# A change to a kernel

A Trainium2 kernel in raw Bass. Each change is traced through the code before it is run; then its result is given, and at the end why.

## The inputs

From the reference program:

~~~python
kernel_name = 'mk_seq_postln_d1_jaxref_r4_87d275'
~~~

The reference program's inputs, by name, type and shape:

~~~text
L0_attn_u: float32 [2, 2048, 512]
L0_attn_W_in: float32 [2184, 512]
L0_attn_conv_w: float32 [1152, 4]
L0_attn_conv_b: float32 [1152]
L0_attn_dt_bias: float32 [8]
L0_attn_A_log: float32 [8]
L0_attn_D: float32 [8]
L0_attn_norm_w: float32 [1024]
L0_attn_W_out: float32 [512, 1024]
L0_ffn_W_up: float32 [2048, 512]
L0_ffn_W_gate: float32 [2048, 512]
L0_ffn_W_down: float32 [512, 2048]
~~~

## The kernel

This version passes the check below. Parts that the changes do not touch are left out, as marked.

~~~python
from contextlib import ExitStack
import concourse.bass as bass
from concourse import mybir
F32 = mybir.dt.float32
F16 = mybir.dt.float16
ALU = mybir.AluOpType
ACT = mybir.ActivationFunctionType
AX = mybir.AxisListType
P = 128
D = 512
NB = 8
T = 512
C = T // P
H = 8
N = 64
KD = D // P
# ... lines 17 to 19 left out
COL_DT = COL_CB + 2 * N
WCOL = COL_DT + H
FW = KF * D
QW = FW // NB // 2
SU = 16.0
SW = 64.0
SY = 64.0
SX = 64.0
INV = 1.0 / (SU * SW)
XS = SY / (2.0 * SU * SW)
EPS = 1e-5
EPS_Q = 1e-8
ULP = 2.0 ** -23
BIG = 3
TILES = 2 * H + 1
SLOTS = 10
# ... lines 36 to 43 stand in the diff
    eng.wait_ge(sem, value)
def wait_apart(eng, sem, value, passed):
    wait(eng, sem, value)
    if not isinstance(value, int):
        eng.sem_inc(passed, 1)
def is_at(t, value):
    return isinstance(t, int) and t == value
def tile_bank(n, j):
    if is_at(n, 0):
        return j % BIG, j // BIG
# ... lines 54 to 59 stand in the diff
    return 2 * h + 1 if h < CB_AT else TILES - 1
def tile_column(j):
    return j * P if j < 2 * CB_AT else COL_CB if j == 2 * CB_AT else (j - 1) * P
def conv_weights(i):
    return i if i < CB_AT else H if i == CB_AT else CB_AT
def silu_count(n, i):
    return n * 10 + (i + 1 if i < CB_AT else i + 2)
def chunk_bank(n, c):
    g = 2 * TILES + c - (TILES if is_at(n, NB - 1) else 0)
    return g % BIG, n * 7 + g // BIG
def chunk_count(n, c):
    return n * 21 + (2 * TILES + c + 1 - (TILES if is_at(n, NB - 1) else 0))
def build(nc, a, out):
    with ExitStack() as ctx:
        keep = {
            "cum_dram": nc.dram_tensor("cum_dram", [2, C, H, P], F32, kind="Internal").ap(),
            "tern_dram": nc.dram_tensor("tern_dram", [3, NB, P, 2 * QW], F16, kind="Internal").ap(),
            "x1_dram": nc.dram_tensor("x1_dram", [NB, C, P, D], F32, kind="Internal").ap(),
            "weights": ctx.enter_context(nc.sbuf_tensor("weights", [P, 2 * KD * WCOL], F16)),
            "ident": ctx.enter_context(nc.sbuf_tensor("ident", [P, P], F32)),
            "ffn_scale": ctx.enter_context(nc.sbuf_tensor("ffn_scale", [P, 3], F32)),
            "exponent": ctx.enter_context(nc.sbuf_tensor("exponent", [P, C], F32)),
            "conv_buf": ctx.enter_context(nc.sbuf_tensor("conv_buf", [P, 2 * (4 + T) + 2 * T], F32)),
            "xin_in": ctx.enter_context(nc.semaphore("xin_in")),
            "tern_in": [ctx.enter_context(nc.semaphore(f"tern_in{w}")) for w in range(3)],
        }
        keep["passed"] = {e: ctx.enter_context(nc.semaphore(f"passed_{e}")) for e in ("sp", "pe", "pool", "dve")}
        stage_a(nc, a, keep)
        stage_b(nc, keep, out)
def stage_a(nc, a, keep):
    cum_dram, tern_dram, x1_dram = keep["cum_dram"], keep["tern_dram"], keep["x1_dram"]
    weights, ident, ffn_scale, exponent = keep["weights"], keep["ident"], keep["ffn_scale"], keep["exponent"]
    passed = keep["passed"]
    with ExitStack() as ctx:
        def sb(name, shape, dt=F32):
            return ctx.enter_context(nc.sbuf_tensor(name, shape, dt))
        def sem(name):
            return ctx.enter_context(nc.semaphore(name))
        def bank(name):
            return ctx.enter_context(nc.psum_tensor(name, [P, 512], F32))
        w_in = weights[:, :].rearrange("p (s k e) -> p s k e", s=2, k=KD)
        w_out = sb("w_out", [P, 2, H, D], F16)
# ... lines 102 to 109 left out
        a_log = sb("a_log", [P, H])
        a_pos = sb("a_pos", [P, H])
# ... lines 112 to 114 left out
        norm_s = sb("norm_s", [P, H])
        raw = sb("raw", [P, 2, 2048])
        y_hi, y_lo = (raw[:, k, :].bitcast(F16).rearrange("p (h t) -> p h t", h=H) for k in range(2))
        raw_q = sb("raw_q", [P, 2, QW])
        abs_sum = sb("abs_sum", [P, 3, 4])
# ... lines 120 to 125 left out
        u_raw = conv_buf[:, 0:KD * T]
        pre = conv_buf[:, 0:2 * (4 + T)].rearrange("p (b t) -> p b t", b=2)
        acc = conv_buf[:, 2 * (4 + T):].rearrange("p (b t) -> p b t", b=2)
        u_hi = sb("u_hi", [P, KD * T], F16)
        u_lo = sb("u_lo", [P, KD * T], F16)
# ... lines 131 to 139 left out
        cum_b = sb("cum_b", [P, H, C, P])
# ... lines 141 to 158 left out
        u_tok = sb("u_tok", [P, 2, D])
        res = sb("res", [P, 2, D])
# ... lines 161 to 163 left out
        rstd = sb("rstd", [P, 2])
        ms = sb("ms", [P, C])
        rms = sb("rms", [P, C])
        ring = [bank(f"ring{k}") for k in range(BIG)]
        p_turn, p_st, p_y, p_misc, p_ssq = (bank(x) for x in ("p_turn", "p_st", "p_y", "p_misc", "p_ssq"))
        consts_in = sem("consts_in")
        raw_in = [sem(f"raw_in{k}") for k in range(2)]
        rawq_in = [sem(f"rawq_in{k}") for k in range(2)]
        u_in = sem("u_in")
        utok_in = [sem(f"utok_in{k}") for k in range(2)]
        cumt_out = sem("cumt_out")
        cumb_in = [sem(f"cumb_in{h}") for h in range(H)]
        x1_out = [sem(f"x1_out{k}") for k in range(2)]
        tern_out = [sem(f"tern_out{k}") for k in range(2)]
        made = sem("made")
        consts_ok = sem("consts_ok")
# ... lines 180 to 186 stand in the diff
        tneg_ok = sem("tneg_ok")
        tern_ok = sem("tern_ok")
        u_hi_ok = sem("u_hi_ok")
        u_lo_ok = sem("u_lo_ok")
        big_full = sem("big_full")
        big_free = [sem(f"big_free{k}") for k in range(BIG)]
        halo_ok = sem("halo_ok")
        tap_ok = sem("tap_ok")
        th_ok = sem("th_ok")
        silu_ok = sem("silu_ok")
        thz_ok = sem("thz_ok")
        misc_full = sem("misc_full")
        misc_free = sem("misc_free")
        dt_v = sem("dt_v")
        dt_a = sem("dt_a")
        cum_ok = sem("cum_ok")
# ... lines 203 to 216 left out
        yg_ok = sem("yg_ok")
        yhi_ok = sem("yhi_ok")
        ylo_ok = sem("ylo_ok")
        sq_ok = sem("sq_ok")
        sqsum_ok = sem("sqsum_ok")
        ssq_full = sem("ssq_full")
        ms_ok = sem("ms_ok")
        rms_ok = sem("rms_ok")
        stat_ok = sem("stat_ok")
        mv_ok = sem("mv_ok")
        var_ok = sem("var_ok")
        rstd_ok = sem("rstd_ok")
        x1_ok = sem("x1_ok")
        def raw_piece(m):
            if m < N_IN:
                c0, w = PIECES[m]
# ... lines 233 to 241 stand in the diff
            return raw_in[m % 2], 16 * (m // 2 + 1)
        def run_steps(eng, step):
            step(0, 0)
            with eng.Fori(0, (NB - 2) // 2) as i:
                step(i * 2 + 1, 1)
                step(i * 2 + 2, 0)
            step(NB - 1, 1)
            step(NB, 0)
        block = ctx.enter_context(nc.Block())
        @block.sync
# ... lines 252 to 262 stand in the diff
                wait_apart(sp, misc_free, n * 3 + 2, passed["sp"])
                sp.dma_start(cum_dram[par].rearrange("c h p -> (c h) p"), cum_t[:, :]).then_inc(cumt_out, 16)
                sp.wait_ge(cumt_out, n * 16 + 16)
            def load_cum(n, par, h):
                wait_apart(sp, seg_ok, n * H + (h + 1 - H), passed["sp"])
                wait_apart(sp, grow_ok, n * H + (h + 1 - H), passed["sp"])
                src = cum_dram[par, :, h, :].rearrange("(o c) p -> o c p", o=1).broadcast_to([P, C, P])
                sp.dma_start(cum_b[:, h, :, :], src).then_inc(cumb_in[h], 16)
            def store_x1(n, c):
                wait_apart(sp, x1_ok, n * C + (c + 1), passed["sp"])
                sp.dma_start(x1_dram[n, c], res[:, c % 2, :]).then_inc(x1_out[c % 2], 16)
            def load_utok(n, c):
                wait_apart(sp, stat_ok, n * C + (c - 1), passed["sp"])
# ... lines 276 to 292 stand in the diff
                        wait_apart(sp, silu_ok, t * 10 + 10, passed["sp"])
                        sp.dma_start(u_raw, a["u_t"][t + 1]).then_inc(u_in, 16)
                    if s == 0 and not is_at(t, 0):
                        load_utok(t - 1, 2)
                        load_utok(t - 1, 3)
                        store_x1(t - 1, 0)
                        store_x1(t - 1, 1)
                    if s == 1 and not is_at(t, 0):
                        store_x1(t - 1, 2)
                        store_x1(t - 1, 3)
                    if is_at(t, NB):
                        continue
                    if s == 2:
                        load_utok(t, 0)
                        load_utok(t, 1)
                    if s <= 5:
                        wait_apart(sp, tern_ok, t * 6 + (s - 1), passed["sp"])
                        sp.dma_start(raw_q[:, s % 2, :],
                                     a["w_ffn"][s // 2, t, :, (s % 2) * QW:(s % 2 + 1) * QW]).then_inc(rawq_in[s % 2], 16)
                    if 3 <= s <= 8:
                        k = s - 3
                        wait_apart(sp, tern_ok, t * 6 + (k + 1), passed["sp"])
                        sp.dma_start(tern_dram[k // 2, t, :, (k % 2) * QW:(k % 2 + 1) * QW],
                                     tern[:, k % 2, :]).then_inc(tern_out[k % 2], 16)
                    if is_at(t, NB - 1):
                        if s == 9:
                            sp.wait_ge(silu_ok, NB * 10)
                            sp.dma_start(conv_buf[:, 0:C * D].rearrange("p (c d) -> p c d", c=C),
# ... lines 321 to 339 left out
        def _(pe):
            def dt_proj(n):
                pe.wait_ge(u_lo_ok, n + 1)
                if is_at(n, 0):
                    pe.wait_ge(w_lo_ok, 1)
                wait(pe, misc_free, n * 3)
                for c in range(C):
                    i = 0
                    for us, ws in ((u_hi, 0), (u_lo, 0), (u_hi, 1)):
                        for k in range(KD):
                            mm = pe.matmul(p_misc[:, c * H:(c + 1) * H], us[:, k * T + c * P:k * T + (c + 1) * P],
                                           w_in[:, ws, k, COL_DT:COL_DT + H], start=(i == 0), stop=(i == 3 * KD - 1))
# ... lines 352 to 360 left out
                pe.transpose(p_misc[0:C * H, 0:P], cum[:, par, :, :].rearrange("p c h -> p (c h)"),
                             ident[:, :]).then_inc(misc_full, 1)
            def tile(n, j):
                b, used = tile_bank(n, j)
                wait(pe, big_free[b], used)
                col = tile_column(j)
                if is_at(n, 0) and col % 512 == 0 and col < COL_CB:
                    pe.wait_ge(w_lo_ok, col // 512 + 2)
                i = 0
                for k in range(KD):
                    for us, ws in ((u_hi, 0), (u_lo, 0), (u_hi, 1)):
                        mm = pe.matmul(ring[b][:, :], w_in[:, ws, k, col:col + P], us[:, k * T:(k + 1) * T],
                                       start=(i == 0), stop=(i == 3 * KD - 1))
                        i += 1
                mm.then_inc(big_full, 1)
            def chunk_out(n, c):
# ... lines 377 to 387 stand in the diff
                        i += 1
                mm.then_inc(big_full, 1)
            def cb(t):
                pe.wait_ge(silu_ok, t * 10 + 10)
                pe.wait_ge(misc_free, t * 3 + 2)
                for c in range(C):
                    mm = pe.matmul(p_misc[:, c * P:(c + 1) * P], b_ch[:, c * P:(c + 1) * P],
                                   c_ch[:, c * P:(c + 1) * P], start=True, stop=True)
                mm.then_inc(misc_full, 1)
            def turn_b(t):
                wait_apart(pe, turn_free, t * 9, passed["pe"])
                for c in range(C):
                    mm = pe.transpose(p_turn[:, c * N:(c + 1) * N], b_ch[:, c * P:(c + 1) * P], ident[0:N, 0:N])
                mm.then_inc(turn_full, 1)
            def turn_x(t, h):
                pe.wait_ge(turn_free, t * 9 + (h + 1))
# ... lines 404 to 459 left out
                        tile(t + 1, tile_of_conv(s - 2 if s < 9 else QC - 1))
                        tile(t + 1, tile_of_z(s - 2))
                    if s == 8 and more:
                        tile(t + 1, tile_of_conv(CB_AT))
                    if s == 5 and more:
                        cum_proj(t + 1)
                    if s == 6 and more:
                        cum_turn(t + 1, 1 - par)
                    if s < H:
                        states(t, s)
                    if 1 <= s <= H:
                        outputs(t, s - 1)
                    if s < H - 1:
                        turn_x(t, s + 1)
            run_steps(pe, step)
        @block.scalar
# ... lines 476 to 498 stand in the diff
                    act.wait_ge(big_full, tile_count(n - 1, TILES - 1))
                act.activation(u_hi[:, :], u_raw, ACT.Copy, scale=SU).then_inc(u_hi_ok, 1)
            def conv_in(n, par, i):
                j = tile_of_conv(i)
                q = conv_weights(i)
                b, used = tile_bank(n, j)
                v = n * QC + i
                buf = (par + i) % 2
                act.wait_ge(big_full, tile_count(n, j))
                wait(act, tap_ok, v * 3 - 3)
                wait(act, silu_ok, silu_count(n, i - 2))
                act.activation(pre[:, buf, 3:3 + T], ring[b][:, :], ACT.Copy, scale=INV)
                act.activation(acc[:, buf, :], ring[b][:, :], ACT.Identity, bias=tap_bias[:, q:q + 1],
                               scale=tap3[:, q:q + 1]).then_inc(big_free[b], 1)
            def conv_tanh(n, par, i):
# ... lines 514 to 516 left out
                act.activation(th[:, buf, :], acc[:, buf, :], ACT.Tanh,
                               scale=1.0 if i == CB_AT else 1.0 / XS).then_inc(th_ok, 1)
            def z_tanh(n, h):
                b, _ = tile_bank(n, tile_of_z(h))
# ... lines 521 to 524 left out
                act.activation(thz[:, h % 2, :], ring[b][:, :], ACT.Tanh, scale=0.5 * INV).then_inc(thz_ok, 1)
            def dt_exp(n):
                act.wait_ge(dt_v, n * DT_V + 2)
                act.activation(dt_e[:, :, :], dt_n[:, :, :], ACT.Exp).then_inc(dt_a, 1)
# ... lines 529 to 531 left out
            def decay(n, par):
                act.wait_ge(misc_free, n * 3 + 1)
                act.activation(dec[:, par, :, :], darg[:, :, :], ACT.Exp).then_inc(dec_ok, 1)
            def exps(t, par, h):
# ... lines 536 to 538 left out
                wait(act, y_full, t * H + (h - 1))
                for c in range(C):
                    ins = act.activation(seg[:, h % 2, c, :], cum_b[:, h, c, :], ACT.Relu,
                                         bias=cum[:, par, c, h:h + 1], scale=-1.0)
                ins.then_inc(seg_ok, 1)
                act.activation(grow[:, h % 2, :, :], cum_b[0:N, h, :, :], ACT.Exp).then_inc(grow_ok, 1)
                act.wait_ge(seg_ok, t * H + (h + 1))
                act.activation(seg[:, h % 2, :, :], seg[:, h % 2, :, :], ACT.Exp, scale=-1.0).then_inc(e_ok, 1)
            def gated(t, h):
                act.wait_ge(yg_ok, t * H + (h + 1))
                if h == 0 and not is_at(t, 0):
                    act.wait_ge(big_full, chunk_count(t - 1, C - 1))
                act.activation(y_hi[:, h, :], yg[:, :], ACT.Copy).then_inc(yhi_ok, 1)
                if h == 0:
                    wait(act, ssq_full, t)
                    act.activation(sq_sum[:, :], yg[:, :], ACT.Square, scale=1.0 / SY).then_inc(sq_ok, 1)
# ... lines 555 to 565 stand in the diff
            act.wait_ge(consts_ok, 7)
            done = 0
            for h in range(H):
                if h == CB_AT:
                    conv_in(0, 0, CB_AT)
                    conv_tanh(0, 0, CB_AT)
                i = h if h < CB_AT else QC - 1
                conv_in(0, 0, i)
                z_tanh(0, h)
                conv_tanh(0, 0, i)
                if h == 0:
                    w_hi(3)
# ... lines 578 to 587 stand in the diff
            while done < N_ABS:
                abs_piece(done)
                done += 1
            def step(t, par):
                if is_at(t, NB):
                    return
                more = not is_at(t, NB - 1)
                for s in range(SLOTS):
                    if s == 3 and more:
                        dt_exp(t + 1)
                    if s == 4 and more:
                        dt_ln(t + 1)
                    if s == 6 and more:
                        decay(t + 1, 1 - par)
                    if s < H:
                        exps(t, par, s)
# ... lines 604 to 607 left out
                    if s == 0 and more:
                        split_u(t + 1)
                    if s == 9 and more:
                        conv_tanh(t + 1, 1 - par, CB_AT)
                        conv_in(t + 1, 1 - par, QC - 1)
                    if s >= 2 and more:
                        z_tanh(t + 1, s - 2)
                        conv_tanh(t + 1, 1 - par, s - 2 if s < 9 else QC - 1)
            run_steps(act, step)
        @block.gpsimd
        def _(pool):
            pool.memset(ident[:, :], 0.0).then_inc(made, 1)
            pool.memset(tri[:, :], 1.0).then_inc(made, 1)
            pool.wait_ge(made, 2)
            pool.affine_select(out=ident[:, :], in_=ident[:, :], compare_op=ALU.not_equal, fill=1.0, base=0,
                               pattern=[[-1, P]], channel_multiplier=1).then_inc(made, 1)
            pool.affine_select(out=tri[:, :], in_=tri[:, :], compare_op=ALU.is_ge, fill=0.0, base=0,
                               pattern=[[1, P]], channel_multiplier=-1).then_inc(made, 1)
            pool.memset(exponent[:, :], -0.5).then_inc(made, 1)
            pool.memset(c_dec[:, :, :, :], 0.0).then_inc(made, 1)
# ... lines 628 to 633 stand in the diff
            def norm_root(n, c):
                pool.wait_ge(var_ok, n * C + (c + 1))
                pool.tensor_tensor(rstd[:, c % 2:c % 2 + 1], var_e[:, c % 2:c % 2 + 1], exponent[:, 0:1],
                                   ALU.pow).then_inc(rstd_ok, 1)
            def b_decay(t, par, h):
                if h == 0:
                    pool.wait_ge(turn_free, t * 9 + 1)
                    pool.wait_ge(dec_ok, t + 1)
                wait(pool, st_full, t * H + (h - 1))
                pool.tensor_tensor(b_dec[:, h % 2, :, :], b_tok[:, :, :],
                                   dec[:, par, :, h:h + 1].broadcast_to([P, C, N]), ALU.mult).then_inc(bdec_ok, 1)
            def state0(t, par, h):
                wait_apart(pool, y_full, t * H + (h - 1), passed["pool"])
                pool.tensor_copy(st[0:N, h % 2, 0, :], carry[:, par, h, :]).then_inc(st0_ok, 1)
            def c_decay(t, h):
                pool.wait_ge(grow_ok, t * H + (h + 1))
                pool.tensor_tensor(c_dec[0:N, h % 2, :, :], grow[:, h % 2, :, :],
                                   c_ch[:, :].rearrange("n (c p) -> n c p", c=C), ALU.mult).then_inc(cdec_ok, 1)
            def gate(t, h):
                pool.wait_ge(y_ok, t * H + (h + 1))
                wait(pool, ylo_ok, t * H + h)
                wait(pool, sq_ok, t * H + h)
                pool.tensor_tensor(yg[:, :], y_ch[:, :], z_ch[:, h, :], ALU.mult).then_inc(yg_ok, 1)
            def y_low(t, h):
                wait_apart(pool, yhi_ok, t * H + (h + 1), passed["pool"])
                pool.tensor_tensor(y_lo[:, h, :], yg[:, :], y_hi[:, h, :], ALU.subtract).then_inc(ylo_ok, 1)
            def add_squares(t, h):
                pool.wait_ge(sq_ok, t * H + (h + 1))
                wait(pool, sqsum_ok, t * (H - 1) + (h - 1))
                pool.tensor_tensor(sq_sum[:, :], sq_sum[:, :], sq[:, :], ALU.add).then_inc(sqsum_ok, 1)
# ... lines 664 to 667 left out
                    if s < H and not is_at(t, NB):
                        b_decay(t, par, s)
                    if s >= 2 and not is_at(t, NB):
                        gate(t, s - 2)
                    if s < H and not is_at(t, NB):
                        state0(t, par, s)
                        c_decay(t, s)
                    if s >= 2 and not is_at(t, NB):
                        y_low(t, s - 2)
                    if s >= 3 and not is_at(t, NB):
                        add_squares(t, s - 2)
                    if s <= 1 and not is_at(t, 0):
                        norm_root(t - 1, 2 * s)
                        norm_root(t - 1, 2 * s + 1)
            run_steps(pool, step)
        @block.vector
# ... lines 684 to 700 stand in the diff
                                         ALU.subtract).then_inc(u_lo_ok, 1)
            def conv(n, par, i):
                b, used = tile_bank(n, tile_of_conv(i))
                q = conv_weights(i)
                v = n * QC + i
                buf = (par + i) % 2
                dve.wait_ge(big_free[b], used + 1)
                dve.tensor_copy(pre[:, buf, 0:3], halo[:, par, q, :]).then_inc(halo_ok, 1)
                dve.wait_ge(halo_ok, v + 1)
                dve.tensor_copy(halo[:, par, q, :], pre[:, buf, T:T + 3])
                for k in range(3):
                    tap = 2 - k
                    if k:
                        dve.wait_ge(tap_ok, v * 3 + k)
                    dve.scalar_tensor_tensor(acc[:, buf, :], pre[:, buf, tap:tap + T], taps[:, q, tap:tap + 1],
                                             acc[:, buf, :], ALU.mult, ALU.add).then_inc(tap_ok, 1)
            def silu(n, par, i):
# ... lines 718 to 721 left out
                if q < H:
                    dve.scalar_tensor_tensor(x_ch[:, q, :], th[:, buf, :], 1.0, acc[:, buf, :], ALU.add,
                                             ALU.mult).then_inc(silu_ok, 1)
                    return
                wait(dve, cdec_ok, n * H)
                dve.scalar_tensor_tensor(c_ch[:, :], th[0:N, buf, :], 1.0, acc[0:N, buf, :], ALU.add,
                                         ALU.mult).then_inc(silu_ok, 1)
                dve.scalar_tensor_tensor(b_ch[:, :], th[N:P, buf, :], 1.0, acc[N:P, buf, :], ALU.add,
                                         ALU.mult).then_inc(silu_ok, 1)
            def z_gate(n, h):
# ... lines 732 to 734 left out
                dve.scalar_tensor_tensor(z_ch[:, h, :], thz[:, h % 2, :], 1.0, ring[b][:, :], ALU.add,
                                         ALU.mult).then_inc(big_free[b], 1)
            def dt_first(n):
                base = n * DT_V
                dve.wait_ge(misc_full, n * 4 + 1)
                dve.scalar_tensor_tensor(dt_x[:, :, :], p_misc[:, 0:C * H].rearrange("p (c h) -> p c h", c=C), INV,
                                         dt_bias[:, :].unsqueeze(1).broadcast_to([P, C, H]), ALU.mult,
                                         ALU.add).then_inc(dt_v, 1)
                dve.wait_ge(dt_v, base + 1)
                dve.scalar_tensor_tensor(dt_n[:, :, :], dt_x[:, :, :], -1.0, dt_x[:, :, :], ALU.mult,
                                         ALU.min).then_inc(dt_v, 1)
            def dt_second(n):
                base = n * DT_V
                dve.wait_ge(dt_a, n * 2 + 1)
                dve.tensor_scalar(dt_w[:, :, :], dt_e[:, :, :], 1.0, 1.0 + ULP, ALU.add, ALU.max).then_inc(dt_v, 1)
                dve.wait_ge(dt_v, base + 3)
                dve.tensor_scalar(dt_m[:, :, :], dt_w[:, :, :], -1.0, None, ALU.add).then_inc(dt_v, 1)
                dve.wait_ge(dt_v, base + 4)
                dve.reciprocal(dt_r[:, :, :], dt_m[:, :, :]).then_inc(dt_v, 1)
            def dt_third(n, par):
# ... lines 755 to 757 left out
                dve.tensor_tensor(dt_q[:, :, :], dt_l[:, :, :], dt_r[:, :, :], ALU.mult).then_inc(dt_v, 1)
                dve.wait_ge(dt_v, base + 6)
                dve.tensor_tensor(dt_s[:, :, :], dt_q[:, :, :], dt_e[:, :, :], ALU.mult).then_inc(dt_v, 1)
                dve.wait_ge(dt_v, base + 7)
                dve.scalar_tensor_tensor(dts[:, par, :, :], dt_x[:, :, :], 0.0, dt_s[:, :, :], ALU.max,
                                         ALU.add).then_inc(dt_v, 1)
                dve.wait_ge(dt_v, base + 8)
                dve.tensor_tensor(da[:, :, :], dts[:, par, :, :], a_neg[:, :].unsqueeze(1).broadcast_to([P, C, H]),
                                  ALU.mult).then_inc(dt_v, 1)
            def cum_read(n, par):
# ... lines 768 to 771 left out
                dve.tensor_tensor(darg[:, :, :], p_misc[:, C * H:2 * C * H].rearrange("p (c h) -> p c h", c=C),
                                  cum[:, par, :, :], ALU.subtract).then_inc(misc_free, 1)
# ... lines 774 to 777 left out
            def cb_read(t):
                dve.wait_ge(misc_full, t * 4 + 4)
                dve.tensor_tensor(cb_mask[:, :, :], p_misc[:, :].rearrange("p (c s) -> p c s", c=C),
                                  tri[:, :].unsqueeze(1).broadcast_to([P, C, P]), ALU.mult).then_inc(misc_free, 1)
# ... lines 782 to 785 left out
            def x_dt(t, par, h):
                dve.wait_ge(turn_full, t * 9 + (h + 2))
                wait(dve, y_full, t * H + (h - 1))
                dve.tensor_tensor(xdt[:, h % 2, :, :], p_turn[:, :].rearrange("p (c e) -> p c e", c=C),
                                  dts[:, par, :, h:h + 1].broadcast_to([P, C, P]), ALU.mult).then_inc(turn_free, 1)
            def within(t, h):
# ... lines 792 to 794 left out
                dve.tensor_tensor(seg[:, h % 2, :, :], seg[:, h % 2, :, :], cb_mask[:, :, :], ALU.mult).then_inc(m_ok, 1)
            def state_update(t, par, h, c):
# ... lines 797 to 803 left out
                dve.scalar_tensor_tensor(dst, st[0:N, h % 2, c, :], grow[:, h % 2, c, P - 1:P],
                                         p_st[0:N, c * P:(c + 1) * P], ALU.mult, ALU.add).then_inc(st_ok, 1)
            def skip(t, h):
                dve.wait_ge(y_full, t * H + (h + 1))
                wait(dve, yg_ok, t * H + h)
                dve.scalar_tensor_tensor(y_ch[:, :], x_ch[:, h, :], d_skip[:, h:h + 1], p_y[:, :],
                                         ALU.mult, ALU.add).then_inc(y_ok, 1)
            def mean_square(n):
                k = (SY * SW) ** 2
                dve.wait_ge(ssq_full, n + 1)
                dve.tensor_scalar(ms[:, :], p_ssq[:, 0:C], k / (H * P), k * EPS, ALU.mult, ALU.add).then_inc(ms_ok, 1)
            def residual(n, c):
# ... lines 816 to 821 left out
                dve.scalar_tensor_tensor(res[:, c % 2, :], ring[b][:, :], rms[:, c:c + 1], u_tok[:, c % 2, :],
                                         ALU.mult, ALU.add).then_inc(big_free[b], 1)
                dve.wait_ge(big_free[b], used + 1)
                dve.bn_stats(stats[:, c % 2, :], res[:, c % 2, :]).then_inc(stat_ok, 1)
                wait_apart(dve, stat_ok, n * C + (c + 1), passed["dve"])
                dve.bn_aggr(mv[:, c % 2, :], stats[:, c % 2, :]).then_inc(mv_ok, 1)
                dve.wait_ge(mv_ok, n * C + (c + 1))
                dve.tensor_scalar(var_e[:, c % 2:c % 2 + 1], mv[:, c % 2, 1:2], EPS, None, ALU.add).then_inc(var_ok, 1)
            def normalise(n, c):
                dve.wait_ge(rstd_ok, n * C + (c + 1))
                dve.tensor_scalar(res[:, c % 2, :], res[:, c % 2, :], mv[:, c % 2, 0:1], rstd[:, c % 2:c % 2 + 1],
                                  ALU.subtract, ALU.mult).then_inc(x1_ok, 1)
            def quantise(t, k):
                w, half = k // 2, k % 2
                dve.wait_ge(rawq_in[half], t * 48 + 16 * (k // 2 + 1))
                dve.tensor_scalar(tneg[:, half, :], raw_q[:, half, :], nthr[:, w:w + 1], -1.0, ALU.is_ge,
                                  ALU.add).then_inc(tneg_ok, 1)
                dve.wait_ge(tneg_ok, t * 6 + (k + 1))
                wait(dve, tern_out[half], t * 48 + 16 * (k // 2))
                dve.scalar_tensor_tensor(tern[:, half, :], raw_q[:, half, :], thr[:, w:w + 1], tneg[:, half, :],
# ... lines 842 to 847 stand in the diff
                dve.tensor_scalar(tap_bias[:, q], conv_b[:, q], k, None, ALU.mult).then_inc(consts_ok, 1)
                dve.tensor_scalar(tap3[:, q], conv_w[:, q, 3], k * INV, None, ALU.mult).then_inc(consts_ok, 1)
            dve.tensor_scalar(norm_s[:, :], norm_w[:, :], SW, None, ALU.mult).then_inc(consts_ok, 1)
# ... lines 851 to 863 stand in the diff
                    silu(0, 0, CB_AT)
                i = h if h < CB_AT else QC - 1
                conv(0, 0, i)
                if h == 0:
                    cum_read(0, 0)
                    cum_turned(0)
                z_gate(0, h)
# ... lines 871 to 880 stand in the diff
            dve.wait_ge(scale_ok, 1)
            dve.tensor_scalar(thr[:, :], ffn_scale[:, :], 0.5, None, ALU.mult).then_inc(scale_ok, 1)
            dve.tensor_scalar(nthr[:, :], ffn_scale[:, :], -0.5, None, ALU.mult).then_inc(scale_ok, 1)
            dve.wait_ge(scale_ok, 3)
            def step(t, par):
                if is_at(t, NB):
                    mean_square(t - 1)
                    for c in range(C):
                        residual(t - 1, c)
                        if c:
                            normalise(t - 1, c - 1)
                    normalise(t - 1, C - 1)
                    return
                more = not is_at(t, NB - 1)
                for s in range(SLOTS):
                    before = s <= 1 and not is_at(t, 0)
# ... lines 897 to 923 left out
                    elif s >= 2 and more:
# ... lines 925 to 932 left out
                    if s == 0 and more:
                        split_u(t + 1)
# ... lines 935 to 949 left out
def stage_b(nc, keep, out):
    tern_dram, x1_dram = keep["tern_dram"], keep["x1_dram"]
    weights, ident, ffn_scale, exponent = keep["weights"], keep["ident"], keep["ffn_scale"], keep["exponent"]
    passed = keep["passed"]
    with ExitStack() as ctx:
        def sb(name, shape, dt=F32):
            return ctx.enter_context(nc.sbuf_tensor(name, shape, dt))
        def sem(name):
            return ctx.enter_context(nc.semaphore(name))
        def bank(name):
            return ctx.enter_context(nc.psum_tensor(name, [P, 512], F32))
        t_ug_k = weights[:, 0:2 * FW].rearrange("p (w k e) -> p w k e", w=2, k=KD)
        t_down = sb("t_down", [P, KF, D], F16)
# ... lines 963 to 965 left out
        x_in = keep["conv_buf"][:, 0:C * D].rearrange("p (c d) -> p c d", c=C)
        x_hi = sb("x_hi", [P, 2, KD, T], F16)
        x_lo = sb("x_lo", [P, 2, KD, T], F16)
        x_res = sb("x_res", [P, 2, D])
# ... lines 970 to 974 left out
        res = sb("ffn_res", [P, 2, D])
# ... lines 976 to 979 left out
        y = sb("ffn_y", [P, 2, D])
# ... lines 981 to 1016 left out
        def _(sp):
            def load_x(n):
                wait_apart(sp, px_full, n * KD, passed["sp"])
                sp.dma_start(x_in[:, :, :], x1_dram[n].rearrange("c p d -> p c d")).then_inc(xin_in, 16)
            def load_res(n, c):
                wait_apart(sp, res_ok, n * C + (c - 1), passed["sp"])
                sp.dma_start(x_res[:, c % 2, :], x1_dram[n, c]).then_inc(xres_in[c % 2], 16)
            def store(n, c):
                wait_apart(sp, y_ok, n * C + (c + 1), passed["sp"])
# ... lines 1026 to 1044 left out
        def _(pe):
            def turn(n, k):
                if k == 0:
                    pe.wait_ge(xin_in, n * 16 + 16)
                wait(pe, xlo_ok, n * KD + (k - 1))
# ... lines 1050 to 1052 left out
            def up_gate(n, par, m):
                if m == 0:
                    pe.wait_ge(xlo_ok, n * KD + KD)
                for w, banks, read, full in ((0, p_up, act_ok, up_full), (1, p_gate, hid_ok, gate_full)):
# ... lines 1057 to 1060 left out
                    for k in range(KD):
                        for xs in (x_hi, x_lo):
                            mm = pe.matmul(banks[m % 2][:, :], t_ug_k[:, w, k, m * P:(m + 1) * P], xs[:, par, k, :],
                                           start=(i == 0), stop=(i == 2 * KD - 1))
# ... lines 1065 to 1079 left out
            for k in range(KD):
                turn(0, k)
            for m in range(KF):
                up_gate(0, 0, m)
                if m >= KF - KD:
                    turn(1, m - (KF - KD))
# ... lines 1086 to 1095 left out
        def _(act):
            def x_high(n, par, k):
                act.wait_ge(px_full, n * KD + (k + 1))
                if k == 0:
                    wait(act, gate_full, n * KF - KF)
                act.activation(x_hi[:, par, k, :], p_x[k % 2][:, :], ACT.Copy, scale=SX).then_inc(xhi_ok, 1)
            def hidden(n, par, m):
                act.wait_ge(up_full, n * KF + (m + 1))
                wait(act, act_ok, n * KF + (m - 1))
                act.activation(th[:, m % 2, :], p_up[m % 2][:, :], ACT.Tanh, scale=tanh_scale[:, 0:1]).then_inc(th_ok, 1)
# ... lines 1106 to 1108 left out
                act.activation(h_hi[:, par, m, :], hid[:, m % 2, :], ACT.Copy).then_inc(hhi_ok, 1)
            for k in range(KD):
                x_high(0, 0, k)
            act.wait_ge(scales_ok, 3)
            for m in range(KF):
                hidden(0, 0, m)
                if m >= KF - KD:
                    x_high(1, 1, m - (KF - KD))
# ... lines 1117 to 1124 left out
        def _(pool):
# ... lines 1126 to 1132 left out
        def _(dve):
            def x_low(n, par, k):
                dve.wait_ge(xhi_ok, n * KD + (k + 1))
                dve.scalar_tensor_tensor(x_lo[:, par, k, :], p_x[k % 2][:, :], SX, x_hi[:, par, k, :], ALU.mult,
                                         ALU.subtract).then_inc(xlo_ok, 1)
            def hidden(n, m):
                dve.wait_ge(th_ok, n * KF + (m + 1))
                dve.scalar_tensor_tensor(act_up[:, m % 2, :], th[:, m % 2, :], 1.0, p_up[m % 2][:, :], ALU.add,
                                         ALU.mult).then_inc(act_ok, 1)
# ... lines 1142 to 1144 left out
                dve.scalar_tensor_tensor(hid[:, m % 2, :], act_up[:, m % 2, :], hid_scale[:, 0:1], p_gate[m % 2][:, :],
                                         ALU.mult, ALU.mult).then_inc(hid_ok, 1)
            def hidden_low(n, par, m):
                dve.wait_ge(hhi_ok, n * KF + (m + 1))
                dve.tensor_tensor(h_lo[:, par, m, :], hid[:, m % 2, :], h_hi[:, par, m, :], ALU.subtract).then_inc(hlo_ok, 1)
            def residual(n, c):
                dve.wait_ge(down_full, n * C + (c + 1))
                dve.wait_ge(xres_in[c % 2], n * 32 + 16 * (c // 2 + 1))
                dve.scalar_tensor_tensor(res[:, c % 2, :], p_down[c % 2][:, :], out_scale[:, 0:1], x_res[:, c % 2, :],
                                         ALU.mult, ALU.add).then_inc(res_ok, 1)
                dve.wait_ge(res_ok, n * C + (c + 1))
                dve.bn_stats(stats[:, c % 2, :], res[:, c % 2, :]).then_inc(stat_ok, 1)
                wait_apart(dve, stat_ok, n * C + (c + 1), passed["dve"])
                dve.bn_aggr(mv[:, c % 2, :], stats[:, c % 2, :]).then_inc(mv_ok, 1)
                dve.wait_ge(mv_ok, n * C + (c + 1))
                dve.tensor_scalar(var_e[:, c % 2:c % 2 + 1], mv[:, c % 2, 1:2], EPS, None, ALU.add).then_inc(var_ok, 1)
            def normalise(n, c):
                dve.wait_ge(rstd_ok, n * C + (c + 1))
                wait(dve, y_out[c % 2], n * 32 + 16 * (c // 2))
                dve.tensor_scalar(y[:, c % 2, :], res[:, c % 2, :], mv[:, c % 2, 0:1], rstd[:, c % 2:c % 2 + 1],
                                  ALU.subtract, ALU.mult).then_inc(y_ok, 1)
            dve.tensor_scalar(tanh_scale[:, :], ffn_scale[:, 0:1], 0.5 / SX, None, ALU.mult).then_inc(scales_ok, 1)
            dve.tensor_scalar(hid_scale[:, :], ffn_scale[:, 0:1], 0.5 / SX / SX, None, ALU.mult).then_inc(scales_ok, 1)
            dve.tensor_tensor(out_scale[:, :], ffn_scale[:, 1:2], ffn_scale[:, 2:3], ALU.mult).then_inc(scales_ok, 1)
            dve.wait_ge(scales_ok, 3)
            for k in range(KD):
                x_low(0, 0, k)
            for m in range(KF):
# ... lines 1173 to 1175 left out
                if m >= KF - KD:
                    x_low(1, 1, m - (KF - KD))
# ... lines 1178 to 1194 left out
def kernel(L0_attn_u, L0_attn_W_in, L0_attn_conv_w, L0_attn_conv_b, L0_attn_dt_bias, L0_attn_A_log, L0_attn_D,
# ... lines 1196 to 1201 left out
    u_blk = u.reshape(nseq, NB // nseq, C, P, D).transpose(1, 0, 2, 3, 4).reshape(NB, C, P, D)
# ... lines 1203 to 1205 left out
    xz = np.stack([x.reshape(H, P, D), z.reshape(H, P, D)], axis=1).reshape(2 * inner, D)
    w_in = np.concatenate([xz, c, b, dt], axis=0)
# ... lines 1208 to 1214 left out
    arrays = {
        "u_t": u_blk.reshape(NB, T, KD, P).transpose(0, 3, 2, 1).reshape(NB, P, KD * T),
        "u_tok": u_blk,
        "w_in": w_in.T.reshape(KD, P, WCOL).transpose(1, 0, 2),
        "w_out": tiles(np.asarray(L0_attn_W_out).T),
# ... lines 1220 to 1224 left out
        "a_log": np.asarray(L0_attn_A_log),
# ... lines 1226 to 1230 left out
    out = nc.dram_tensor("out", (NB, C, P, D), F32, kind="ExternalOutput").ap()
# ... lines 1232 to 1234 left out
    return np.ascontiguousarray(got.reshape(NB // nseq, nseq, T, D).transpose(1, 0, 2, 3).reshape(nseq, NB // nseq * T, D))
~~~

## The check

Each version is built for the chip and then run in the instruction-level simulator with its race detector on. The run must end, and the outputs must be finite and agree with the reference within bounds. A version can fail by a data race, a semaphore race, a deadlock, NaN or inf, wrong values, a read of memory that it has not written, or a refusal by the build. The simulator fills memory that was never written with NaN and refuses most reads of bytes that still belong to an earlier tile.

## Change 1, to the kernel above

~~~diff
--- before.py
+++ after.py
@@ -36,8 +36,7 @@
 CB_AT = 7
 DT_V = 9
 PIECES = [(COL_CB, 2 * N + H)] + [(c0, 512) for c0 in range(0, COL_CB, 512)]
-N_IN, N_OUT, N_ABS = len(PIECES), 2, 12
-N_RAW = N_IN + N_OUT + N_ABS
+N_IN, N_ABS = len(PIECES), 12
 def wait(eng, sem, value):
     if isinstance(value, int) and value <= 0:
         return
@@ -54,6 +53,8 @@
     return (j - C) % BIG, n * 7 + (j - C) // BIG
 def tile_count(n, j):
     return j + 1 if is_at(n, 0) else n * 21 + (j - C + 1)
+def abs_engine(i):
+    return (1, i // 3 + 1) if i % 3 == 2 else (0, i - i // 3 + 1)
 def tile_of_conv(i):
     return 2 * i if i <= CB_AT else 2 * CB_AT + 1
 def tile_of_z(h):
@@ -180,7 +181,9 @@
         a_exp = sem("a_exp")
         w_hi_ok = sem("w_hi_ok")
         w_lo_ok = sem("w_lo_ok")
-        abs_ok = sem("abs_ok")
+        wout_in = sem("wout_in")
+        wout_ok = sem("wout_ok")
+        abs_ok = [sem(f"abs_ok{k}") for k in range(2)]
         abs_col_ok = sem("abs_col_ok")
         abs_full = sem("abs_full")
         scale_ok = sem("scale_ok")
@@ -233,9 +236,6 @@
                 dst = raw[:, m % 2, 0:KD * w].rearrange("p (k e) -> p k e", k=KD)
                 return a["w_in"][:, :, c0:c0 + w], dst
             i = m - N_IN
-            if i < N_OUT:
-                return a["w_out"][:, 2048 * i:2048 * (i + 1)], raw[:, m % 2, :]
-            i -= N_OUT
             src = a["w_ffn"][i // 4, 2 * (i % 4):2 * (i % 4) + 2].rearrange("n p q -> p n q")
             return src, raw[:, m % 2, :].rearrange("p (n q) -> p n q", n=2)
         def raw_arrived(m):
@@ -252,11 +252,12 @@
         def _(sp):
             def load_raw(m):
                 i = m - 2
-                if 0 <= i < N_IN + N_OUT:
+                if 0 <= i < N_IN:
                     wait_apart(sp, w_hi_ok, i + 1, passed["sp"])
                     wait_apart(sp, w_lo_ok, i + 1, passed["sp"])
                 elif i >= 0:
-                    wait_apart(sp, abs_ok, i - N_IN - N_OUT + 1, passed["sp"])
+                    k, count = abs_engine(i - N_IN)
+                    sp.wait_ge(abs_ok[k], count)
                 src, dst = raw_piece(m)
                 sp.dma_start(dst, src).then_inc(raw_in[m % 2], 16)
             def store_cum(n, par):
@@ -276,17 +277,20 @@
                 sp.dma_start(u_tok[:, c % 2, :], a["u_tok"][n, c]).then_inc(utok_in[c % 2], 16)
             load_raw(0)
             sp.dma_start(u_raw, a["u_t"][0]).then_inc(u_in, 16)
+            load_raw(1)
             for dst, src in ((conv_w[:, :, :], a["conv_w"]), (conv_b[:, :], a["conv_b"]), (norm_w[:, :], a["norm_w"])):
                 sp.dma_start(dst, src).then_inc(consts_in, 16)
             for dst, src in ((dt_bias, a["dt_bias"]), (a_log, a["a_log"]), (d_skip, a["d_skip"])):
                 sp.dma_start(dst[:, :], src.rearrange("(o h) -> o h", o=1).broadcast_to([P, H])).then_inc(consts_in, 16)
-            for m in range(1, N_IN):
+            for m in range(2, N_IN):
                 load_raw(m)
+            sp.dma_start(cum_b[:, :, :, :].rearrange("p h c t -> p (h c t)"), a["w_out"]).then_inc(wout_in, 16)
+            for i in range(N_ABS):
+                load_raw(N_IN + i)
             store_cum(0, 0)
+            sp.wait_ge(wout_ok, 3)
             for h in range(H):
                 load_cum(0, 0, h)
-            for m in range(N_IN, N_RAW):
-                load_raw(m)
             def step(t, par):
                 for s in range(SLOTS):
                     if s == 0 and not (is_at(t, NB) or is_at(t, NB - 1)):
@@ -377,11 +381,12 @@
                 b, used = chunk_bank(n, c)
                 pe.wait_ge(big_free[b], used)
                 if c == 0:
-                    pe.wait_ge(ylo_ok, n * H + H)
                     if is_at(n, 0):
-                        pe.wait_ge(w_lo_ok, N_IN + N_OUT)
+                        pe.wait_ge(wout_ok, 3)
                 i = 0
                 for h in range(H):
+                    if c == 0 and h >= H - 2:
+                        pe.wait_ge(ylo_ok, n * H + (h + 1))
                     for ys, ws in ((y_hi, 0), (y_hi, 1), (y_lo, 0)):
                         mm = pe.matmul(ring[b][:, :], ys[:, h, c * P:(c + 1) * P], w_out[:, ws, h, :],
                                        start=(i == 0), stop=(i == 3 * H - 1))
@@ -476,23 +481,16 @@
         def _(act):
             def w_hi(m):
                 act.wait_ge(*raw_arrived(m))
-                if m < N_IN:
-                    c0, w = PIECES[m]
-                    act.activation(w_in[:, 0, :, c0:c0 + w], raw[:, m % 2, 0:KD * w].rearrange("p (k e) -> p k e", k=KD),
-                                   ACT.Copy, scale=SW).then_inc(w_hi_ok, 1)
+                c0, w = PIECES[m]
+                act.activation(w_in[:, 0, :, c0:c0 + w], raw[:, m % 2, 0:KD * w].rearrange("p (k e) -> p k e", k=KD),
+                               ACT.Copy, scale=SW).then_inc(w_hi_ok, 1)
+            def abs_piece(i):
+                if abs_engine(i)[0] != 0:
                     return
-                if m == N_IN:
-                    act.wait_ge(consts_ok, 7)
-                for k in range(4):
-                    h = 4 * (m - N_IN) + k
-                    ins = act.activation(w_out[:, 0, h, :], raw[:, m % 2, k * D:(k + 1) * D], ACT.Copy,
-                                         scale=norm_s[:, h:h + 1])
-                ins.then_inc(w_hi_ok, 1)
-            def abs_piece(i):
-                m = N_IN + N_OUT + i
+                m = N_IN + i
                 act.wait_ge(*raw_arrived(m))
                 act.activation(raw[:, m % 2, :], raw[:, m % 2, :], ACT.Abs,
-                               accum_out=abs_sum[:, i // 4, i % 4:i % 4 + 1]).then_inc(abs_ok, 1)
+                               accum_out=abs_sum[:, i // 4, i % 4:i % 4 + 1]).then_inc(abs_ok[0], 1)
             def split_u(n):
                 act.wait_ge(u_in, n * 16 + 16)
                 if not is_at(n, 0):
@@ -555,11 +553,11 @@
                 else:
                     wait(act, sqsum_ok, t * (H - 1) + (h - 1))
                     act.activation(sq[:, :], yg[:, :], ACT.Square, scale=1.0 / SY).then_inc(sq_ok, 1)
-            act.wait_ge(consts_in, 16 * 6)
-            act.activation(a_pos[:, :], a_log[:, :], ACT.Exp).then_inc(a_exp, 1)
             w_hi(0)
             split_u(0)
             w_hi(1)
+            act.wait_ge(consts_in, 16 * 6)
+            act.activation(a_pos[:, :], a_log[:, :], ACT.Exp).then_inc(a_exp, 1)
             dt_exp(0)
             dt_ln(0)
             w_hi(2)
@@ -578,10 +576,7 @@
                     decay(0, 0)
                 elif h == 1:
                     w_hi(4)
-                elif h == 2:
-                    w_hi(N_IN)
-                    w_hi(N_IN + 1)
-                else:
+                elif h >= 3:
                     for _ in range(2):
                         abs_piece(done)
                         done += 1
@@ -628,6 +623,17 @@
             pool.memset(st[:, :, :, :], 0.0).then_inc(made, 1)
             pool.memset(carry[:, :, :, :], 0.0).then_inc(made, 1)
             pool.wait_ge(made, 8)
+            pool.wait_ge(consts_ok, 7)
+            pool.wait_ge(wout_in, 16)
+            for h in range(H):
+                ins = pool.tensor_scalar(cum_b[:, h, :, :], cum_b[:, h, :, :], norm_s[:, h:h + 1], None, ALU.mult)
+            ins.then_inc(wout_ok, 1)
+            pool.wait_ge(wout_ok, 1)
+            rows = cum_b[:, :, :, :].rearrange("p h c t -> p (h c t)")
+            w_out_hi, w_out_lo = (w_out[:, k, :, :].rearrange("p h d -> p (h d)") for k in range(2))
+            pool.tensor_copy(w_out_hi, rows).then_inc(wout_ok, 1)
+            pool.wait_ge(wout_ok, 2)
+            pool.tensor_tensor(w_out_lo, rows, w_out_hi, ALU.subtract).then_inc(wout_ok, 1)
             def rms_root(n):
                 pool.wait_ge(ms_ok, n + 1)
                 pool.tensor_tensor(rms[:, :], ms[:, :], exponent[:, :], ALU.pow).then_inc(rms_ok, 1)
@@ -684,17 +690,17 @@
         def _(dve):
             def w_lo(m):
                 dve.wait_ge(w_hi_ok, m + 1)
-                if m < N_IN:
-                    c0, w = PIECES[m]
-                    dve.scalar_tensor_tensor(w_in[:, 1, :, c0:c0 + w],
-                                             raw[:, m % 2, 0:KD * w].rearrange("p (k e) -> p k e", k=KD), SW,
-                                             w_in[:, 0, :, c0:c0 + w], ALU.mult, ALU.subtract).then_inc(w_lo_ok, 1)
+                c0, w = PIECES[m]
+                dve.scalar_tensor_tensor(w_in[:, 1, :, c0:c0 + w],
+                                         raw[:, m % 2, 0:KD * w].rearrange("p (k e) -> p k e", k=KD), SW,
+                                         w_in[:, 0, :, c0:c0 + w], ALU.mult, ALU.subtract).then_inc(w_lo_ok, 1)
+            def abs_piece(i):
+                if abs_engine(i)[0] != 1:
                     return
-                for k in range(4):
-                    h = 4 * (m - N_IN) + k
-                    ins = dve.scalar_tensor_tensor(w_out[:, 1, h, :], raw[:, m % 2, k * D:(k + 1) * D],
-                                                   norm_s[:, h:h + 1], w_out[:, 0, h, :], ALU.mult, ALU.subtract)
-                ins.then_inc(w_lo_ok, 1)
+                m = N_IN + i
+                dve.wait_ge(*raw_arrived(m))
+                dve.tensor_reduce(abs_sum[:, i // 4, i % 4:i % 4 + 1], raw[:, m % 2, :], AX.X, ALU.add,
+                                  apply_absolute_value=True).then_inc(abs_ok[1], 1)
             def split_u(n):
                 dve.wait_ge(u_hi_ok, n + 1)
                 dve.scalar_tensor_tensor(u_lo[:, :], u_raw, SU, u_hi[:, :], ALU.mult,
@@ -842,6 +848,9 @@
                                          ALU.is_gt, ALU.add).then_inc(tern_ok, 1)
             dve.memset(ones[:, :], 1.0)
             dve.memset(halo[:, :, :, :], 0.0)
+            w_lo(0)
+            split_u(0)
+            w_lo(1)
             dve.wait_ge(consts_in, 16 * 6)
             for q, k in ((slice(0, H), 0.5 * XS), (slice(H, QC), 0.5)):
                 dve.tensor_scalar(taps[:, q, :], conv_w[:, q, :], k, None, ALU.mult).then_inc(consts_ok, 1)
@@ -851,13 +860,11 @@
             dve.wait_ge(a_exp, 1)
             dve.tensor_scalar(a_neg[:, :], a_pos[:, :], -1.0, None, ALU.mult).then_inc(consts_ok, 1)
             dve.wait_ge(consts_ok, 8)
-            w_lo(0)
-            split_u(0)
-            w_lo(1)
             dt_first(0)
             dt_second(0)
             dt_third(0, 0)
             w_lo(2)
+            done = 0
             for h in range(H):
                 if h == CB_AT:
                     conv(0, 0, CB_AT)
@@ -871,10 +878,15 @@
                 silu(0, 0, i)
                 if h < 2:
                     w_lo(3 + h)
-                if h == 2:
-                    w_lo(N_IN)
-                    w_lo(N_IN + 1)
-            dve.wait_ge(abs_ok, N_ABS)
+                if h >= 3:
+                    for _ in range(2):
+                        abs_piece(done)
+                        done += 1
+            while done < N_ABS:
+                abs_piece(done)
+                done += 1
+            for k, count in (abs_engine(N_ABS - 2), abs_engine(N_ABS - 1)):
+                dve.wait_ge(abs_ok[k], count)
             dve.tensor_reduce(abs_col[:, :], abs_sum[:, :, :], AX.X, ALU.add).then_inc(abs_col_ok, 1)
             dve.wait_ge(abs_full, 1)
             dve.tensor_scalar(ffn_scale[:, :], p_ssq[:, 0:3], 1.0 / (FW * P), EPS_Q, ALU.mult, ALU.add).then_inc(scale_ok, 1)
~~~

### Trace

1. Hunks in order.
- Constants: `N_OUT` and `N_RAW` are dropped. New `abs_engine(i)`. `abs_ok` becomes two semaphores; `wout_in` and `wout_ok` are new.
- `raw_piece`: the w_out pieces are gone, so abs piece i is m = N_IN + i.
- SP: `load_raw` waits on `abs_ok[k]`. `load_raw(1)` moves ahead of the constants. w_out is loaded into `cum_b`. The abs loads now precede `store_cum` and `load_cum`, and a wait for `wout_ok` 3 is added.
- PE `chunk_out`: the `ylo_ok` wait for n*H+H is split to h = 6 and 7, and `wout_ok` replaces `w_lo_ok`.
- ACT: `w_hi` shrinks, `abs_piece` takes two thirds of the pieces, and the constants wait moves later.
- Pool: scales w_out in `cum_b` and splits it into `w_out` hi and lo.
- DVE: `w_lo` shrinks, a new `abs_piece` uses `tensor_reduce`, the prologue is reordered, and the end waits for both semaphores.

2. Counts. H = 8 and COL_CB is 2048 (17 tiles: `j * P` reaches 2048 after 16), so PIECES has 1 + 4 = 5 entries and N_IN = 5. `abs_engine` gives 0→(0,1), 1→(0,2), 2→(1,1), 3→(0,3), 4→(0,4), 5→(1,2), 9→(0,7), 10→(0,8), 11→(1,4). ACT owns eight pieces and DVE owns 2, 5, 8 and 11. Each tuple equals the owner's running count. The final waits are `abs_ok[0]` ≥ 8 and `abs_ok[1]` ≥ 4, which covers every `abs_sum` column.

3. Does the raw double buffer still hold? m = 5 waits w_hi/w_lo 4, m = 6 waits 5, m = 7 waits abs piece 0, m = 9 waits piece 2 on DVE, and m = 16 waits piece 9, (0,7). Each load waits for the reader of m-2, which used the same half. The expected value is `16 * (m // 2 + 1)`: m = 7 gives 64 on `raw_in[1]`, its fourth load (1, 3, 5, 7). Two loads of one half are never in flight together, so the skill's DMA-page hazard of two DMAs sharing a semaphore does not arise.

4. Can the prologue lock up? ACT and DVE both take pieces 0,1 at h=3, then 2,3; 4,5; 6,7; 8,9; then 10,11. ACT piece 4 at h=5 needs m = 9, hence DVE piece 2 at h=4. DVE reaches that after `silu(0,0,4)`, fed by ACT's `conv_tanh` of h=4, issued before ACT's own pieces of that trip. Piece 8 (m = 13) needs piece 6, ACT at h=6. Piece 11 (m = 16) needs piece 9, ACT at h=7. No edge points backward. SP reaches `store_cum` only after piece 9, and no ACT or DVE prologue line printed waits on `cumt_out` or `cumb_in`. No cycle.

5. Early part. ACT does `w_hi(0)`, `split_u(0)`, `w_hi(1)`, then waits for the constants. DVE does `w_lo(0)`, `split_u(0)`, `w_lo(1)`, then waits for the same. SP issues m = 0, u, m = 1 and all six constants before any wait, so 96 arrives. `a_exp` follows `w_hi(1)`, and DVE waits for it afterwards. `load_raw(4)` needs w_lo 3, which DVE gives after `dt_third`. That chain needs PE and ACT. `dt_first` still follows the constants wait and `consts_ok` 8.

6. w_out through `cum_b`. `cum_b` is [128, 8, 4, 128] fp32, 4096 elements a row. The removed slices show `a["w_out"]` as rows of 2 × 2048. Row position h*512+d matches `w_out[:, k, h, :]`, so `norm_s[:, h:h+1]` scales the right head. Pool waits `consts_ok` 7: taps, bias and tap3 twice is 6, norm_s is the seventh. It also waits `wout_in` 16. All operands are SBUF, none PSUM. The fp32-to-fp16 subtract has the form of `y_low`.

7. Only the last of eight Pool multiplies increments `wout_ok`. Does 1 cover the first seven? The Trainium skill's GPSIMD page says each core starts N+1 after finishing its share of N, and completion needs all eight cores; the share is the same 16 partitions throughout. The last completion therefore implies the earlier ones. The copy increments to 2, waited on before the subtract reads `w_out_hi`; the subtract gives 3.

8. Overwriting `cum_b`: SP waits `wout_ok` 3 before the first `load_cum`, and all Pool reads end by 3. ACT reads `cum_b` only in `exps`, whose wait lines are left out but unchanged. If PE meets block 0 with a symbolic n, `is_at(n, 0)` is false and its wait is absent. `cum_b` used in any output still had to pass SP's `wout_ok` 3, so `w_out` is ordered through the chain exps, within, outputs.

9. `y_hi` and `y_lo` alias raw. raw[0] is last read by DVE piece 11 (m = 16), where ACT used to read it. `gated(0,0)` on ACT writes `y_hi` after `yg_ok` 1, which follows Pool gate, `y_ok` and DVE `skip`, all after the DVE prologue. raw[1] is last written by ACT piece 10; `y_low` waits `yhi_ok` from ACT. Both close.

10. `chunk_out`: heads 0 to 5 are read with no local wait. Who orders `y_low` of head 5? For n < 7, chunk 0 is at g = 34, so its bank was last used at position 31, tile 14 of block n+1, the CB tile. ACT frees it in `conv_in`. Gate(6) waits `ylo_ok` 6, and ACT `gated(6)` waits for gate(6). If `gated(6)` precedes that `conv_in`, head 5 is covered; those ACT lines are left out.

11. For n = 7, g = 17 and the bank's last user is chunk 1 of block 6, which says nothing about block 7. If `outputs(7, 7)` waits for y_ok of head 6, `skip` of head 6 gives gate(5) and `ylo_ok` 5 only. Head 5 then needs another PE wait, such as that of the squares sum on `sqsum_ok`, whose last add follows `y_low` of head 7 on Pool. Whether it stands before `chunk_out` is in lines left out. A possible race, not a shown one. Heads 6 and 7 are waited for at n*8+7 and n*8+8, and chunks 1 to 3 follow them.

12. `tensor_reduce` with absolute value runs along the free axis on VectorE, fp32 in SBUF: 2048 elements into one column. The value equals the ACT accumulation up to rounding. SBUF does not grow, and the semaphores grow by three.

13. Weighing. Staging, buffers, counts and deadlock paths all close. The riskiest new access is the unwaited read of `y_lo` head 5 in the last block, whose closing line would be a PE wait in the omitted part. No printed line shows a failure, so a pass is forecast, with a data race as the alternative.

Verdict before the run: it passes the check (chance of passing: 72 in 100).

### Result

The version failed with a data race.

~~~text
RaceCondition: Single-core race (core 0)
READ(raw) without proper synchronization with prior op WRITE(raw) which is Activation instruction #833, but this READ is only synchronized with Activation instructions through #832.
Prior Instruction I-4538 : ACT Activation wait:S[yg_ok]>=62 out=[dt.float16@raw_set+2560:[[8192, 128], [1, 512]]] in=[dt.float32@yg_set:[[512, 128], [1, 512]], 0, 1, 0] func=ActivationFunctionType.Copy  update:S[yhi_ok]++1
Current Instruction I-3179 :  PE Matmult out=[dt.float32@ring2_set:[[512, 128], [1, 512]]] in=[dt.float16@w_out_set+2560:[[8192, 128], [1, 512]], dt.float16@raw_set+2560:[[8192, 128], [1, 128]]] start_tensor_calc=False stop_tensor_calc=False tile_size=(128, 128) tile_position=(0, 0) 
~~~

## Trying a fix

Step 11 found it. The Activation write waits for `yg_ok` 62 = 7*8+6 and starts at 2560 = 5*512: `y_hi` of head 5, block 7. The PE read into `ring2` (17 % 3) is `chunk_out(7, 0)`; `h >= H - 2` leaves that head without its `ylo_ok` wait.

~~~diff
--- before.py
+++ after.py
@@ -386,5 +386,5 @@
                 i = 0
                 for h in range(H):
-                    if c == 0 and h >= H - 2:
+                    if c == 0 and h >= H - 3:
                         pe.wait_ge(ylo_ok, n * H + (h + 1))
                     for ys, ws in ((y_hi, 0), (y_hi, 1), (y_lo, 0)):
~~~

Chunk 0 now waits for `ylo_ok` n*8+6 before head 5. `y_low` of head 5 waits for `yhi_ok`, so both halves are covered, and `gate` of head 5 already waits for head 4. Pool raises the count in order, and the later waits for 7 and 8 stood there before, so no new cycle arises. The remaining risk is a fault hidden in the tail of block 7 or in stage b. Chance of passing: 90 in 100.

The patched version passed the check.

The run confirms that chunk 0 lacked only an order for head 5: with the wait the check passes, the tail of block 7 and stage b included. It was not run on a chip. The patch cures the fault. It gives up only the freedom to start head 5 before its `y_low`; heads 0 to 4 keep theirs, and their order rests partly on left-out PE lines.

## Why change 1 failed

The rule is that a matmul may read `y_hi` of a head only after a wait, direct or through a chain, that proves that head's copy, and `y_lo` only after one that proves its subtraction; `gate` of the same head done is not enough. By the overview page of the Trainium skill, unsynchronised engines on the same memory are a real hazard. Before the change `pe.wait_ge(ylo_ok, n * H + H)` protected all heads. Fifteen matmuls precede this read, so whether a chip would show stale bytes is a matter of timing.

The trace in hindsight. Step 11 reached the block and the head, with the right previous user of the bank, then stopped at "A possible race, not a shown one", and step 13 forecast a pass. The fault lay in that weighing: a wait on `sqsum_ok` before `chunk_out` was supposed as protection, although no printed line has it. The wait that did protect head 5 was printed, among the removed lines.

The printed chain `wait(dve, yg_ok, t * H + h)` in `skip` and `wait(pool, ylo_ok, t * H + h)` in `gate` reaches one head short: at head 6 it proves `gate` of head 5 and `ylo_ok` for five heads. Step 11 wrote this down itself, and it should have outweighed the supposed wait.

Steps 10 and 13 asked about `y_lo` of head 5. Its `y_hi` is read first and was equally uncovered. The counts of step 2, eight and four for `abs_ok`, hold.

To carry over. When a wait for all heads is narrowed to the last few, compute for the last block too, where the ring bank's previous user differs, which head the remaining waits prove, and treat a chain that ends one head short as a race.
